# Start of the final gather from the expert output slots, the routing table entry it reads, and the schedule that folds the gathered rows into the result

A Trainium2 kernel in raw Bass, reviewed for correctness before it was run.

## The reference

~~~python
import numpy as np
import jax
import jax.numpy as jnp
def _softmax(x, axis=-1):
    return jax.nn.softmax(x, axis=axis)
def _gelu(x):
    return jax.nn.gelu(x, approximate=True)
def _silu(x):
    return jax.nn.silu(x)
def _sigmoid(x):
    return jax.nn.sigmoid(x)
def _layernorm(x, axis=-1, eps=1e-05):
    m = jnp.mean(x, axis=axis, keepdims=True)
    v = jnp.var(x, axis=axis, keepdims=True)
    return (x - m) / jnp.sqrt(v + eps)
def _scatter_add(tgt, idx, src, axis=0):
    return tgt.at[idx].add(src)
def _segment_sum(src, seg, n):
    return jax.ops.segment_sum(src, seg, n)
kernel_name = 'mk_xattn_ffn_d1_seqx_r4_1a51a3'
def setup_inputs(seed: int=0):
    np.random.seed(seed)
    _w = jnp.asarray
    def _rec_inputs():
        import jax
        import jax.numpy as jnp
        _rk = jax.random.key(seed)
        x = 7.22e-05 + 1 * jax.random.normal(jax.random.fold_in(_rk, 1), (4, 512, 512), jnp.float32)
        _lenS = 512 - jax.random.randint(jax.random.fold_in(_rk, 7), (4,), 0, max(1, 512 // 4) + 1, jnp.int32)
        _lenS2 = 512 - jax.random.randint(jax.random.fold_in(_rk, 8), (4,), 0, max(1, 512 // 4) + 1, jnp.int32)
        _ctx_2048P = jax.random.normal(jax.random.fold_in(_rk, 11), (4, 16, 512), jnp.float32)
        _ctx_2048c = jax.random.dirichlet(jax.random.fold_in(_rk, 511), 0.3 * jnp.ones((16,), jnp.float32), (4, 512))
        _ctx_2048t = jnp.einsum('bsk,bkd->bsd', _ctx_2048c, _ctx_2048P)
        _ctx_2048t = _ctx_2048t * jax.lax.rsqrt(jnp.mean(jnp.square(_ctx_2048t)) + 1e-12) * 0.953939
        ctx_2048 = 4.13588e-05 + 0.999923 * (_ctx_2048t + 0.3 * jax.random.normal(jax.random.fold_in(_rk, 611), (4, 512, 512), jnp.float32))
        return (x, ctx_2048)
    x, ctx_2048 = _rec_inputs()
    def _L0_xattn_setup():
        import jax, jax.numpy as jnp
        import numpy as np
        B, S, DIM, HD = (4, 256, 512, 128)
        H = DIM // HD
        GN_EPS = 0.001
        def _decay_masks(n_heads, seq_len):
            gam = 1.0 - 2.0 ** (-5.0 - jnp.arange(n_heads, dtype=jnp.float32))
            idx = jnp.arange(seq_len, dtype=jnp.float32)
            expo = idx[None, :] - idx[:, None]
            D = jnp.where(expo[None, :, :] <= 0, gam[:, None, None] ** expo[None, :, :], 0.0)
            return D / jnp.sqrt(D.sum(axis=-1))[:, None, :]
        key = jax.random.key(seed)
        ks = jax.random.split(key, 8)
        x = jax.random.normal(ks[0], (B, S, DIM), dtype=jnp.float32)
        k = jax.random.normal(ks[1], (B, S, DIM), dtype=jnp.float32)
        v = jax.random.normal(ks[2], (B, S, DIM), dtype=jnp.float32)
        Wh = jax.random.normal(ks[3], (H, HD, HD), dtype=jnp.float32) / np.sqrt(HD)
        wg_w = jax.random.normal(ks[4], (DIM, DIM), dtype=jnp.float32) / np.sqrt(DIM)
        wo_w = jax.random.normal(ks[5], (DIM, DIM), dtype=jnp.float32) / np.sqrt(DIM)
        gn_gamma = jnp.ones((DIM,), dtype=jnp.float32)
        gn_beta = jnp.zeros((DIM,), dtype=jnp.float32)
        return {'x': x, 'k': k, 'v': v, 'Wh': Wh, 'wg_w': wg_w, 'wo_w': wo_w, 'gn_gamma': gn_gamma, 'gn_beta': gn_beta}
    _L0_xattn_all = _L0_xattn_setup()
    _L0_xattn_in = {k: v for k, v in _L0_xattn_all.items() if k in ('Wh', 'wg_w', 'wo_w', 'gn_gamma', 'gn_beta')}
    del _L0_xattn_all
    def _L0_ffn_setup():
        import jax, jax.numpy as jnp
        import numpy as np
        DIM = 512
        INTER = 352
        E = 16
        TOPK = 4
        G = 4
        TOPK_G = 2
        N_SHARED = 2
        SHARED_INTER = N_SHARED * INTER
        ROUTE_SCALE = 1.0
        def _moe_forward(x, Wg, W1, W3, W2, Ws1, Ws3, Ws2):
            B, S, D = x.shape
            xt = x.reshape(-1, D)
            T = xt.shape[0]
            scores = jax.nn.softmax(xt @ Wg.T, axis=-1)
            sg = scores.reshape(T, G, E // G)
            group_scores = sg.max(axis=-1)
            gidx = jax.lax.top_k(group_scores, TOPK_G)[1]
            gmask = jax.nn.one_hot(gidx, G, dtype=jnp.float32).sum(axis=1) > 0
            masked = jnp.where(gmask[:, :, None], sg, -jnp.inf).reshape(T, E)
            topi = jax.lax.top_k(masked, TOPK)[1]
            weights = jnp.take_along_axis(scores, topi, axis=1) * ROUTE_SCALE
            combine = jnp.zeros((T, E), xt.dtype).at[jnp.arange(T)[:, None], topi].add(weights)
            h = jax.nn.silu(jnp.einsum('td,eid->eti', xt, W1)) * jnp.einsum('td,eid->eti', xt, W3)
            expert_out = jnp.einsum('eti,edi->etd', h, W2)
            y = jnp.einsum('etd,te->td', expert_out, combine)
            z = jax.nn.silu(xt @ Ws1.T) * (xt @ Ws3.T) @ Ws2.T
            return (y + z).reshape(B, S, D)
        key = jax.random.key(seed)
        ks = jax.random.split(key, 8)
        s = 0.02
        x = jax.random.normal(ks[0], (1, 512, DIM), dtype=jnp.float32)
        Wg = jax.random.normal(ks[1], (E, DIM), dtype=jnp.float32) * s
        W1 = jax.random.normal(ks[2], (E, INTER, DIM), dtype=jnp.float32) * s
        W3 = jax.random.normal(ks[3], (E, INTER, DIM), dtype=jnp.float32) * s
        W2 = jax.random.normal(ks[4], (E, DIM, INTER), dtype=jnp.float32) * s
        Ws1 = jax.random.normal(ks[5], (SHARED_INTER, DIM), dtype=jnp.float32) * s
        Ws3 = jax.random.normal(ks[6], (SHARED_INTER, DIM), dtype=jnp.float32) * s
        Ws2 = jax.random.normal(ks[7], (DIM, SHARED_INTER), dtype=jnp.float32) * s
        return {'x': x, 'Wg': Wg, 'W1': W1, 'W3': W3, 'W2': W2, 'Ws1': Ws1, 'Ws3': Ws3, 'Ws2': Ws2}
    _L0_ffn_all = _L0_ffn_setup()
    _L0_ffn_in = {k: v for k, v in _L0_ffn_all.items() if k in ('Wg', 'W1', 'W3', 'W2', 'Ws1', 'Ws3', 'Ws2')}
    del _L0_ffn_all
    return {'x': x, 'ctx_2048': ctx_2048, 'L0_xattn_Wh': _L0_xattn_in['Wh'], 'L0_xattn_wg_w': _L0_xattn_in['wg_w'], 'L0_xattn_wo_w': _L0_xattn_in['wo_w'], 'L0_xattn_gn_gamma': _L0_xattn_in['gn_gamma'], 'L0_xattn_gn_beta': _L0_xattn_in['gn_beta'], 'L0_ffn_Wg': _L0_ffn_in['Wg'], 'L0_ffn_W1': _L0_ffn_in['W1'], 'L0_ffn_W3': _L0_ffn_in['W3'], 'L0_ffn_W2': _L0_ffn_in['W2'], 'L0_ffn_Ws1': _L0_ffn_in['Ws1'], 'L0_ffn_Ws3': _L0_ffn_in['Ws3'], 'L0_ffn_Ws2': _L0_ffn_in['Ws2']}
def reference(x, ctx_2048, L0_xattn_Wh, L0_xattn_wg_w, L0_xattn_wo_w, L0_xattn_gn_gamma, L0_xattn_gn_beta, L0_ffn_Wg, L0_ffn_W1, L0_ffn_W3, L0_ffn_W2, L0_ffn_Ws1, L0_ffn_Ws3, L0_ffn_Ws2):
    import jax
    import jax.numpy as jnp
    def _L0_xattn_ref(x, k, v, Wh, wg_w, wo_w, gn_gamma, gn_beta):
        import jax, jax.numpy as jnp
        import numpy as np
        B, S, DIM, HD = (4, 256, 512, 128)
        H = DIM // HD
        GN_EPS = 0.001
        def _decay_masks(n_heads, seq_len):
            gam = 1.0 - 2.0 ** (-5.0 - jnp.arange(n_heads, dtype=jnp.float32))
            idx = jnp.arange(seq_len, dtype=jnp.float32)
            expo = idx[None, :] - idx[:, None]
            D = jnp.where(expo[None, :, :] <= 0, gam[:, None, None] ** expo[None, :, :], 0.0)
            return D / jnp.sqrt(D.sum(axis=-1))[:, None, :]
        b, s, dim = x.shape
        h, hd, _ = Wh.shape
        xh = x.reshape(b, s, h, hd)
        kh = k.reshape(b, s, h, hd)
        vh = v.reshape(b, s, h, hd)
        Q = jnp.einsum('bshd,hde->bshe', xh, Wh)
        K = jnp.einsum('bshd,hde->bshe', kh, Wh)
        V = jnp.einsum('bshd,hde->bshe', vh, Wh)
        scores = jnp.einsum('bshe,bthe->bhst', Q, K) / jnp.sqrt(jnp.float32(hd))
        Dn = _decay_masks(h, s)
        masked = scores * Dn[None, :, :, :]
        A = jnp.maximum(jnp.abs(masked.sum(axis=0)), 1.0)
        O = jnp.einsum('hst,bthe->bshe', A, V).reshape(b, s, dim)
        mu = O.mean(axis=-1, keepdims=True)
        var = O.var(axis=-1, keepdims=True)
        Y = (O - mu) / jnp.sqrt(var + GN_EPS) * gn_gamma + gn_beta
        W = jax.nn.relu(x @ wg_w)
        return W * Y @ wo_w
    def _L0_ffn_ref(x, Wg, W1, W3, W2, Ws1, Ws3, Ws2):
        import jax, jax.numpy as jnp
        import numpy as np
        DIM = 512
        INTER = 352
        E = 16
        TOPK = 4
        G = 4
        TOPK_G = 2
        N_SHARED = 2
        SHARED_INTER = N_SHARED * INTER
        ROUTE_SCALE = 1.0
        def _moe_forward(x, Wg, W1, W3, W2, Ws1, Ws3, Ws2):
            B, S, D = x.shape
            xt = x.reshape(-1, D)
            T = xt.shape[0]
            scores = jax.nn.softmax(xt @ Wg.T, axis=-1)
            sg = scores.reshape(T, G, E // G)
            group_scores = sg.max(axis=-1)
            gidx = jax.lax.top_k(group_scores, TOPK_G)[1]
            gmask = jax.nn.one_hot(gidx, G, dtype=jnp.float32).sum(axis=1) > 0
            masked = jnp.where(gmask[:, :, None], sg, -jnp.inf).reshape(T, E)
            topi = jax.lax.top_k(masked, TOPK)[1]
            weights = jnp.take_along_axis(scores, topi, axis=1) * ROUTE_SCALE
            combine = jnp.zeros((T, E), xt.dtype).at[jnp.arange(T)[:, None], topi].add(weights)
            h = jax.nn.silu(jnp.einsum('td,eid->eti', xt, W1)) * jnp.einsum('td,eid->eti', xt, W3)
            expert_out = jnp.einsum('eti,edi->etd', h, W2)
            y = jnp.einsum('etd,te->td', expert_out, combine)
            z = jax.nn.silu(xt @ Ws1.T) * (xt @ Ws3.T) @ Ws2.T
            return (y + z).reshape(B, S, D)
        return _moe_forward(x, Wg, W1, W3, W2, Ws1, Ws3, Ws2)
    x = x + _L0_xattn_ref(_layernorm(x, axis=-1), ctx_2048, ctx_2048, L0_xattn_Wh, L0_xattn_wg_w, L0_xattn_wo_w, L0_xattn_gn_gamma, L0_xattn_gn_beta)
    x = x + _L0_ffn_ref(_layernorm(x, axis=-1), L0_ffn_Wg, L0_ffn_W1, L0_ffn_W3, L0_ffn_W2, L0_ffn_Ws1, L0_ffn_Ws3, L0_ffn_Ws2)
    return x
_drawn_inputs = setup_inputs
def setup_inputs(seed=0):
    import zlib
    import numpy as np
    out = dict(_drawn_inputs(seed))
    spreads = {'L0_xattn_gn_gamma': (1.0, 0.2), 'L0_xattn_gn_beta': (0.0, 0.1)}
    factors = {'L0_ffn_Wg': 8.0,
     'L0_ffn_W1': 8.0,
     'L0_ffn_W3': 7.864,
     'L0_ffn_W2': 7.886,
     'L0_ffn_Ws1': 8.0,
     'L0_ffn_Ws3': 8.0,
     'L0_ffn_Ws2': 8.0}
    for name, (base, spread) in spreads.items():
        noise = np.random.default_rng([zlib.crc32(name.encode()), seed]).standard_normal(out[name].shape)
        drawn = base * np.exp(spread * noise) if base else spread * noise
        out[name] = jnp.asarray(drawn.astype(out[name].dtype))
    for name, factor in factors.items():
        out[name] = (out[name] * factor).astype(out[name].dtype)
    return out
~~~

## The kernel before

This version passed the check below.

Parts that the change does not touch are left out, as marked.

~~~python
from contextlib import ExitStack
import concourse.bass as bass
from concourse import mybir
ALU = mybir.AluOpType
ACT = mybir.ActivationFunctionType
F32 = mybir.dt.float32
F32R = mybir.dt.float32r
BF16 = mybir.dt.bfloat16
I32 = mybir.dt.int32
U32 = mybir.dt.uint32
AX = mybir.AxisListType.X
P = 128
B, S, D = 4, 512, 512
H, HD = 4, 128
KT = D // P
ST = S // P
Q = 32
NQ = P // Q
TOK = B * S
NT = TOK // P
E, G, TOPG, TOPK = 16, 4, 2, 4
EG = E // G
INTER = 352
IC = 3
N_SHARED = 2
XR = 4
XG = 4
GR = 4
NW = E + N_SHARED
W13 = KT * 2 * INTER
WCOL = W13 + IC * D
NR = TOK * TOPK // P + E
NRP = NR + 4
PIECE = WCOL // NT
LN_EPS, GN_EPS = 1e-5, 1e-3
OUT = -1e30
LAG, PACE = 3, 5
C_ID, C_EPS, C_REST = 0, 128, 130
C_UP, C_ONE = 130, 258
C_IOTA, C_CAP, C_LT, C_LG, C_TILE, C_KDEC = 386, 402, 418, 674, 690, 770
C_ALL = 786
HC_W, HC_WT = TOK, TOK + HD
HCOL = TOK + 2 * HD
AT_OFF = [0, 512, 896, 1152]
AT_COL = 1280
PART = 8
V_BANK = [1, 0, 2, 3]
def pipeline(eng, tiles, parts, ramp=2, ring=2, each_pass=None):
    most = max(a for a, _ in parts)
    least = min(a for a, _ in parts)
    lo = min(max(0, ramp - least), tiles)
    hi = max(lo, tiles - max(0, most))
    hi -= (hi - lo) % ring
    def peeled(s):
        for ahead, fn in parts:
            t = s + ahead
            if 0 <= t < tiles:
                fn(t, t % ring, t // ring)
    for s in range(-max(0, most), lo):
        peeled(s)
    if hi > lo:
        with eng.Fori(0, (hi - lo) // ring) as j:
            if each_pass:
                each_pass(j)
            for u in range(ring):
                for ahead, fn in parts:
                    t = lo + u + ahead
                    fn(ring * j + t, t % ring, j + t // ring)
    for s in range(hi, tiles - min(0, least)):
        peeled(s)
def stream(eng, phases, aheads, ring, ramp=2):
    most, least = max(aheads), min(aheads)
    starts = [sum(ph[0] for ph in phases[:i]) for i in range(len(phases) + 1)]
    def peeled(s):
        for i, ahead in enumerate(aheads):
            for p, (tiles, looped, fns, each_pass) in enumerate(phases):
                t = s + ahead - starts[p]
                if 0 <= t < tiles and fns[i]:
                    fns[i](t, t % ring, t // ring)
    at = -max(0, most)
    for p, (tiles, looped, fns, each_pass) in enumerate(phases):
        lo = starts[p] + min(max(0, ramp - least), tiles)
        hi = max(lo, starts[p] + tiles - max(0, most))
        hi = hi - (hi - lo) % ring if looped else lo
        while at < lo:
# ... lines 86 to 100 left out
def xattn_moe(nc, x, heads, wg, wo, gn, wr, wexp, tables, qdecay, out):
    outer = ExitStack()
    with outer:
        def psum(name, shape, dt):
            return outer.enter_context(nc.psum_tensor(name, shape, dt))
        def sem(name):
            return outer.enter_context(nc.semaphore(name))
        def keep(name, shape, dt):
            return outer.enter_context(nc.sbuf_tensor(name, shape, dt))
# ... lines 110 to 114 left out
        with ExitStack() as parts:
            q_hi = parts.enter_context(nc.sbuf_tensor("q_hi", [P, B, S], F32R))
            q_lo = parts.enter_context(nc.sbuf_tensor("q_lo", [P, B, S], F32R))
            parts.enter_context(nc.sbuf_tensor("raw_keep", [P, WCOL - 2 * B * S + KT * D], F32))
            v_lo = parts.enter_context(nc.sbuf_tensor("v_lo", [P, ST, B * HD], F32R))
# ... lines 120 to 123 left out
        with ExitStack() as front:
            wg_hi = front.enter_context(nc.sbuf_tensor("wg_hi", [P, KT, D], F32R))
            wg_lo = front.enter_context(nc.sbuf_tensor("wg_lo", [P, KT, D], F32R))
        with ExitStack() as early:
            def sb1(name, shape, dt):
                return early.enter_context(nc.sbuf_tensor(name, shape, dt))
# ... lines 130 to 132 left out
            with ExitStack() as parts:
                at_lo = parts.enter_context(nc.sbuf_tensor("at_lo", [P, AT_COL], F32R))
# ... lines 135 to 142 left out
        with ExitStack() as routing:
            routing.enter_context(nc.sbuf_tensor("whi_first", [P, WCOL], F32))
            def sb4(name, shape, dt):
                return routing.enter_context(nc.sbuf_tensor(name, shape, dt))
# ... lines 147 to 156 left out
        with ExitStack() as late:
            late.enter_context(nc.sbuf_tensor("heads_keep", [P, KT * D + B * S + 2 * HCOL + AT_COL + HD + H * S + B + 2 * D], F32))
            wo_hi = late.enter_context(nc.sbuf_tensor("wo_hi", [P, KT, D], F32R))
            wo_lo = late.enter_context(nc.sbuf_tensor("wo_lo", [P, KT, D], F32R))
# ... lines 161 to 163 left out
        with ExitStack() as front:
            xn_hi = front.enter_context(nc.sbuf_tensor("xn_hi", [P, 2, KT, P], F32R))
            xn_lo = front.enter_context(nc.sbuf_tensor("xn_lo", [P, 2, KT, P], F32R))
        with ExitStack() as mid:
            def sb2(name, shape, dt):
                return mid.enter_context(nc.sbuf_tensor(name, shape, dt))
# ... lines 170 to 178 left out
            st3 = sb2("st3", [P, NT, H, 6], F32)
            mv3 = sb2("mv3", [P, NT, 2], F32)
            sd3 = sb2("sd3", [P, 3, NT], F32)
            with ExitStack() as parts:
                ctx_hi = parts.enter_context(nc.sbuf_tensor("ctx_hi", [P, TOK], F32R))
                ctx_lo = parts.enter_context(nc.sbuf_tensor("ctx_lo", [P, TOK], F32R))
                at_hi = parts.enter_context(nc.sbuf_tensor("at_hi", [P, AT_COL], F32R))
            xr = sb2("xr", [P, XR, D], F32)
            xT = sb2("xT", [P, 2, KT, P], F32R)
            xT_lo = sb2("xT_lo", [P, 2, KT, P], F32R)
            xT2 = sb2("xT2", [P, 2, KT, P], F32)
        def sb3(name, shape, dt):
            return keep(name, shape, dt)
        xg = sb3("xg", [P, XG, D], F32)
        xhi = sb3("xhi", [P, 2, KT * P], F32R)
        xlo = sb3("xlo", [P, 2, KT * P], F32R)
        top8 = sb3("top8", [P, NT, 8], F32)
        top8f = sb3("top8f", [P, NT, 8], F32)
        score = sb3("score", [P, NT, E], F32)
        total = sb3("total", [P, 2, NT], F32)
        hx = sb3("hx", [P, IC * P], F32)
        hhi = sb3("hhi", [P, IC * P], F32R)
        hlo = sb3("hlo", [P, IC * P], F32R)
        sg = sb3("sg", [P, INTER], F32)
        ntile = sb3("ntile", [P, 2, E], F32)
        slotf = sb3("slotf", [P, NT * TOPK], F32)
        sloti = sb3("sloti", [P, NT * TOPK], I32)
        tabf = sb3("tabf", [1, NRP + E], F32)
        order = sb3("order", [1, NRP + E], I32)
        packf = sb3("packf", [1, NR // XG], F32)
        packed = sb3("packed", [1, NR // XG], I32)
        ecmp = sb3("ecmp", [1, NR, E], F32)
        ysb = sb3("ysb", [P, 2, D], F32)
        scat = sb3("scat", [P, XR, D], F32)
        wo_sb = raw[:, 1, 0:KT * D].rearrange("p (k n) -> p k n", k=KT)
        gate_gamma, gate_beta = head_in[:, 0, 2 * S:3 * S], head_in[:, 0, 3 * S:4 * S]
        gath = raw[:, :, :].rearrange("p a n -> p (a n)")[:, 0:GR * TOPK * D].rearrange("p (r k n) -> p r k n", r=GR, k=TOPK)
        ps = psum("ps", [P, 8, 512], F32)
        gate_d = nc.dram_tensor("gate_d", [TOK, D], F32, kind="Internal").ap()
        xn_d = nc.dram_tensor("xn_d", [TOK, D], F32, kind="Internal").ap()
        xslot_d = nc.dram_tensor("xslot_d", [NR * P, D], F32, kind="Internal").ap()
        yslot_d = nc.dram_tensor("yslot_d", [NR * P, D], F32, kind="Internal").ap()
        qdec_loaded = sem("qdec_loaded")
        c_loaded, t_loaded, w3_loaded = sem("c_loaded"), sem("t_loaded"), sem("w3_loaded")
        w1_loaded = [sem(f"w1_loaded{c}") for c in range(KT)]
        x_loaded = [sem(f"x_loaded{r}") for r in range(XR)]
        cbf_ready, zero_ready, zeroed = sem("cbf_ready"), sem("zero_ready"), sem("zeroed")
        s1_stats, s1_aggr, s1_std, s1_rstd, s1_xn = (sem(f"s1_{n}") for n in ("stats", "aggr", "std", "rstd", "xn"))
        s1_tr = sem("s1_tr")
        s1_xT, s1_xlo, s1_xnT = sem("s1_xT"), sem("s1_xlo"), sem("s1_xnT")
        wg_high, wg_low, warm = sem("wg_high"), sem("wg_low"), sem("warm")
        s1_mm = sem("s1_mm")
        s1_gate = sem("s1_gate")
        gate_stored = [sem(f"gate_stored{p}") for p in range(2)]
        head_loaded = [sem(f"head_loaded{p}") for p in range(2)]
        g_mm, g_ready, v_mm, v_ready, q_mm, q_ready = (sem(n) for n in ("g_mm", "g_ready", "v_mm", "v_ready", "q_mm", "q_ready"))
# ... lines 235 to 251 left out
        first_hi, first_lo, w_hi = (sem(n) for n in ("first_hi", "first_lo", "w_hi"))
        w13_ready, w2_ready = sem("w13_ready"), sem("w2_ready")
        xg_loaded = [sem(f"xg_loaded{r}") for r in range(XG)]
        x_tr = sem("x_tr")
        x_hi, x_lo = sem("x_hi"), sem("x_lo")
        mm1 = sem("mm1")
        silu, h_ready, h_tr, h_hi, h_lo, h_pad = (sem(n) for n in ("silu", "h_ready", "h_tr", "h_hi", "h_lo", "h_pad"))
        mm2 = sem("mm2")
        y_out = sem("y_out")
        y_stored = [sem(f"y_stored{p}") for p in range(2)]
        scat_loaded = [sem(f"scat_loaded{r}") for r in range(XR)]
        scattered = [sem(f"scattered{r}") for r in range(XR)]
# ... lines 264 to 266 left out
        block = outer.enter_context(nc.Block())
        def hold(eng, sem, value):
            if type(value) is not int:
                value = eng.snap(eng.to_reg(value))
# ... lines 271 to 275 left out
        def _(sp):
# ... lines 277 to 333 left out
            def store_y(t, r, turn):
                p = r % 2
                sp.wait_ge(y_out, 2 + NT + t + 1)
                sp.dma_start(rows(yslot_d, t), ysb[:, p, :]).then_inc(y_stored[p], 16)
            def store_out(t, r, turn):
                sp.wait_ge(y_out, 2 + NT + NR + t + 1)
# ... lines 340 to 353 left out
        def _(pool):
# ... lines 355 to 386 left out
            def first_gates():
                pool.wait_ge(gate_loaded[0], 16)
                pool.wait_ge(w3_loaded, 48)
                pool.wait_ge(s_mm, ST * (H - 1))
                pool.tensor_tensor(gate_gamma, gin[:, 0, :], gn_sb[:, 0, :], ALU.mult).then_inc(gate_affine, 1)
                pool.tensor_tensor(gate_beta, gin[:, 0, :], gn_sb[:, 1, :], ALU.mult).then_inc(gate_affine, 1)
                pool.sem_inc(o_gamma, 1)
                pool.sem_inc(o_beta, 1)
# ... lines 395 to 415 left out
            def split(o, p, half, before):
# ... lines 417 to 424 left out
                hold(pool, w_hi, 2 * o - 2)
                pool.tensor_tensor(wlo[:, p, down], raw[:, p, down], whi[:, p, down].bitcast(F32), ALU.subtract).then_inc(w2_ready, 1)
            def next_raw(o, p):
                hold(pool, w13_ready, o + 1)
                hold(pool, w2_ready, o + 1)
                pool.dma_start(raw[:, p, :], wexp[bass.ds(o + 2, 1), :, :].rearrange("a p n -> p (a n)")).then_inc(raw_loaded[p], 16)
            def affine(t, p, half):
                hold(pool, o_normed, t + 1)
                pool.tensor_tensor(o_sb[:, bass.ds(t, 1), :], o_sb[:, bass.ds(t, 1), :], gn_sb[:, 0:1, :], ALU.mult).then_inc(o_gamma, 1)
                hold(pool, o_gamma, t + 1)
                pool.tensor_tensor(o_sb[:, bass.ds(t, 1), :], o_sb[:, bass.ds(t, 1), :], gn_sb[:, 1:2, :], ALU.add).then_inc(o_beta, 1)
            def first_low(t):
                pool.wait_ge(first_hi, t + 1)
# ... lines 438 to 452 left out
            pool.wait_ge(first_lo, NT)
            pool.sem_inc(w2_ready, 1)
            pool.wait_ge(gated, NT)
            pool.memset(hx[:, :], 0.0).then_inc(h_pad, 1)
# ... lines 457 to 460 left out
            pool.wait_ge(rt_slots, 1)
            pool.wait_ge(zeroed, 16 * (NR // 8))
            for t in range(NT):
                if t == XR:
                    pool.wait_ge(rt_slots, 2)
                pool.wait_ge(mm1, 2 + (26 * t + 51) // 32)
                pool.wait_ge(scat_loaded[t % XR], 16 * (t // XR + 1))
                if t >= 2:
                    pool.wait_ge(scattered[(t - 2) % XR], 16 * TOPK * ((t - 2) // XR + 1))
                for k in range(TOPK):
                    pool.indirect_dma_start(
                        out=xslot_d, out_offset=bass.IndirectOffsetOnAxis(ap=sloti[:, t * TOPK + k:t * TOPK + k + 1], axis=0),
                        in_=scat[:, t % XR, :], in_offset=None).then_inc(scattered[t % XR], 16)
            pool.wait_ge(w13_ready, 2)
            pool.wait_ge(w2_ready, 2)
            pool.wait_ge(rt_done, 1)
            def tiles_through(o):
                return pool.value_load(order[0:1, bass.ds(o + NRP - 2, 1)], min_val=NT, max_val=NT + NR)
            def set_and_next(o, p, half):
                split(o + 2, p, half + 1, tiles_through(o + 2))
                if type(o) is int and o == 0:
                    pool.wait_ge(first_lo, 2 * NT)
                    pool.dma_start(raw[:, 1, :], wexp[3, :, :]).then_inc(raw_loaded[1], 16)
                next_raw(o + 2, p)
            pipeline(pool, NW - 4, [(0, set_and_next)])
            for o in range(NW - 2, NW):
                split(o, o % 2, o // 2, tiles_through(o))
            for p in range(2):
                pool.wait_ge(y_stored[p], 16 * (NR // 2))
            pool.wait_ge(w2_ready, NW)
            for t in range(NT):
                pool.wait_ge(mm1, 2 + NT + NR + (26 * t + 38) // 32)
                if t >= GR:
                    pool.wait_ge(comb, TOPK * (t - GR + 1))
                for k in range(TOPK):
                    pool.indirect_dma_start(
                        out=gath[:, t % GR, k, :], out_offset=None, in_=yslot_d,
                        in_offset=bass.IndirectOffsetOnAxis(ap=sloti[:, t * TOPK + k:t * TOPK + k + 1], axis=0)).then_inc(gathered[t % GR], 16)
        @block.scalar
        def _(act):
            act.sem_inc(s1_gate, 2)
            act.sem_inc(y_out, 2)
            act.wait_ge(zero_ready, 1)
            act.activation(sd3[:, 0, 0:1], zero[:, 0:1], ACT.Sqrt).then_inc(warm, 1)
            act.wait_ge(c_loaded, 16)
            def wg_split(ks):
                for k in ks:
                    act.wait_ge(w1_loaded[k], 16)
                    act.activation(wg_hi[:, k, :], wg_sb[:, k, :], ACT.Copy).then_inc(wg_high, 1)
            def std_1(t, p, half):
                act.wait_ge(s1_aggr, t + 1)
                act.activation(sd1[:, p, 0:1], mv1[:, p, 1:2], ACT.Sqrt, bias=const[:, C_EPS:C_EPS + 1]).then_inc(s1_std, 1)
                if type(t) is int and t == 0:
                    wg_split((0, 1))
            def evac_1(t, p, half):
                act.wait_ge(s1_tr, XR + t + 1)
                act.wait_ge(s1_mm, t + 1)
                act.activation(xn_hi[:, p, :, :], ps[:, p, :], ACT.Copy).then_inc(s1_xT, 1)
            def keep_1(t, p, half):
# ... lines 520 to 626 left out
            def silu_g(base):
                def fn(t, p, half):
                    act.wait_ge(mm1, 2 + base + t + 1)
                    act.wait_ge(h_ready, base + t)
                    act.activation(sg[:, :], ps[:, 2, 0:INTER], ACT.Silu).then_inc(silu, 1)
                return fn
            def x_high(base):
                def fn(t, p, half):
                    act.wait_ge(x_tr, XG + base + t + 1)
                    act.wait_ge(mm1, base + t + 1)
                    act.activation(xhi[:, p, :], ps[:, p, :], ACT.Copy).then_inc(x_hi, 1)
                return fn
# ... lines 639 to 666 left out
            def y_evac(t, p, half):
                act.wait_ge(mm2, NT + t + 1)
                if type(t) is not int or t >= 2:
                    act.wait_ge(y_stored[p], 16 * half)
                act.activation(ysb[:, p, :], ps[:, 5 + p, :], ACT.Copy).then_inc(y_out, 1)
            def x_high_on(t, p, half):
# ... lines 673 to 692 left out
        def _(pe):
# ... lines 694 to 731 left out
            def queries(h):
                pe.wait_ge(g_ready, h + 1)
                for b in range(B):
                    pe.wait_ge(q_ready, B * h + max(b - 1, 0))
                    pe.matmul(ps[:, 2 + b % 2, :], g_sb[:, :], xnT[:, h:h + 1, b * S:(b + 1) * S],
                              start=True, stop=True).then_inc(q_mm, 1)
# ... lines 738 to 746 left out
            def v_rows(h):
                pe.wait_ge(o_ready, max(ST * h - 1, 0))
                pe.wait_ge(sum_w, B * (h + 1))
                pe.matmul(ps[:, 6, :], ones, w_sum, start=True, stop=True).then_inc(sum_mm, 1)
            def scores(h):
# ... lines 752 to 754 left out
                for j in range(ST):
                    pe.wait_ge(s_abs, ST * h + max(j - 1, 0))
                    dst = ps[:, 4 + j % 2, 0:S - P * j]
                    for b in range(B):
# ... lines 759 to 770 left out
            def products(h, before_last=None):
# ... lines 772 to 774 left out
                for i in range(ST):
                    if before_last and i == ST - 1:
                        before_last()
                    pe.wait_ge(at_rest, ST * h + i + 1)
                    pe.wait_ge(o_ready, ST * h + max(i - 1, 0))
                    for j in range(i + 1):
                        blk = slice(AT_OFF[j] + (i - j) * P, AT_OFF[j] + (i - j + 1) * P)
# ... lines 782 to 838 left out
            def up(base, which, halves=(0, 1)):
                def fn(t, r, turn):
# ... lines 841 to 858 left out
                    if 1 in halves:
                        mm.then_inc(mm1, 1)
                return fn
            def first(t, place):
# ... lines 863 to 885 left out
            def down(base, which):
                def fn(t, r, turn):
# ... lines 888 to 890 left out
                    if base == NT and type(t) is int and t == NR - 1:
                        pe.wait_ge(y_out, base + t + 1)
                        pe.sem_inc(mm2, 1)
                        return
                    pe.wait_ge(w2_ready, need)
                    pe.wait_ge(y_out, base + t + 1)
                    for k in range(IC):
# ... lines 898 to 936 left out
        def _(dve):
            def norm_1(t, r, turn):
# ... lines 939 to 945 left out
                dve.wait_ge(s1_rstd, t + 1)
                dve.tensor_scalar(xq[:, r, :], xq[:, r, :], mv1[:, p, 0:1], sd1[:, p, 1:2], ALU.subtract, ALU.mult).then_inc(s1_xn, 1)
            def low_1(t, r, turn):
                p = r % 2
# ... lines 950 to 967 left out
            def queries(h):
                dve.wait_ge(s_mm, ST * h)
                for b in range(B):
                    dve.wait_ge(q_mm, B * h + b + 1)
                    dve.tensor_tensor(q_sb[:, b:b + 1, :], ps[:, 2 + b % 2:3 + b % 2, :], qdec[:, h:h + 1, :], ALU.mult).then_inc(q_ready, 1)
            def context_sum(h):
                dve.wait_ge(head_loaded[h % 2], 64 + 16 * (h // 2))
                dve.wait_ge(sum_w, B * h)
                dve.tensor_reduce(ctx_sum[:, :], head_in[:, h % 2, 0:TOK].rearrange("p (b s) -> p b s", b=B), AX, ALU.add).then_inc(sum_c, 1)
            def scores(h):
                for j in range(ST):
                    dve.wait_ge(s_abs, ST * h + j + 1)
                    blk = at_sb[:, AT_OFF[j]:AT_OFF[j] + S - P * j]
                    dve.tensor_scalar(blk, blk, 1.0, 0.0, ALU.subtract, ALU.max).then_inc(at_max, 1)
                    if j == 1 and h + 1 < H:
                        gram(h + 1)
            def products(h, i):
# ... lines 985 to 988 left out
                dve.tensor_tensor(o_sb[:, mine, h * HD:(h + 1) * HD], ps[:, 6 + i % 2, :].rearrange("p (b n) -> p b n", b=B),
                                  v_sum.rearrange("p (b n) -> p b n", b=B), ALU.add).then_inc(o_ready, 1)
            def statistics(h, i):
                dve.wait_ge(o_ready, ST * h + i + 1)
# ... lines 993 to 998 left out
            def rstd_o(i):
# ... lines 1000 to 1002 left out
                dve.wait_ge(o_inv, i + 1)
                dve.scalar_tensor_tensor(sd3[:, 2, mine], mv3[:, mine, 0], -1.0, sd3[:, 1, mine], ALU.mult, ALU.mult).then_inc(o_rstd, 1)
            def gate_o(t, p, half):
                dve.wait_ge(o_beta, t + 1)
                dve.wait_ge(gate_loaded[p], 16 * (half + 1))
                dve.tensor_tensor(o_sb[:, bass.ds(t, 1), :], gin[:, p:p + 1, :], o_sb[:, bass.ds(t, 1), :], ALU.mult).then_inc(gated, 1)
            def values_rest(h):
                for tt in range(ST):
                    dve.wait_ge(v_ready, ST * h + tt + 1)
                    dve.tensor_tensor(v_lo[:, tt, :], ps[:, V_BANK[tt], :], v_hi[:, tt, :].bitcast(F32), ALU.subtract).then_inc(v_rest, 1)
            def first_centred():
                dve.wait_ge(gate_affine, 2)
                dve.wait_ge(o_aggr, 1)
                dve.scalar_tensor_tensor(gin[:, 0, :], o_sb[:, 0, :], mv3[:, 0, 0:1], gate_gamma, ALU.subtract, ALU.mult).then_inc(o_gated, 1)
            def first_scaled():
                dve.wait_ge(o_rstd, 1)
                dve.wait_ge(o_gated, 1)
                dve.scalar_tensor_tensor(o_sb[:, 0, :], gin[:, 0, :], sd3[:, 1, 0:1], gate_beta, ALU.mult, ALU.add).then_inc(gated, 1)
            def a_low(t, r, turn):
                p, half = r % 2, 2 * turn + r // 2
# ... lines 1023 to 1075 left out
            def norm_x1(t, r, turn):
                p, half = r % 2, 2 * turn + r // 2
                dve.wait_ge(a_mm, t + 1)
                dve.wait_ge(x3_loaded[p], 16 * (half + 1))
                dve.tensor_tensor(x1[:, bass.ds(t, 1), :], ps[:, 2 + p:3 + p, :], xin[:, p:p + 1, :], ALU.add).then_inc(x1_ready, 1)
                hold(dve, x1_ready, t + 1)
                dve.bn_stats(st1[:, p, :], x1[:, bass.ds(t, 1), :]).then_inc(l_stats, 1)
                hold(dve, l_stats, t + 1)
                dve.bn_aggr(mv1[:, p, :], st1[:, p, :]).then_inc(l_aggr, 1)
            def norm_x2(t, r, turn):
# ... lines 1086 to 1093 left out
                dve.tensor_scalar(xr[:, r:r + 1, :], x1[:, bass.ds(t, 1), :], mv1[:, p, 0:1], sd1[:, p, 1:2],
                                  ALU.subtract, ALU.mult).then_inc(xn_ready, 1)
            steps = [0]
            def step(ins):
# ... lines 1098 to 1100 left out
            def h_mult(base):
                def fn(t, p, half):
                    dve.wait_ge(silu, base + t + 1)
                    dve.wait_ge(h_tr, base + t)
                    dve.tensor_tensor(hx[:, 0:INTER], ps[:, 3, 0:INTER], sg[:, :], ALU.mult).then_inc(h_ready, 1)
                return fn
            def x_turn(base):
# ... lines 1108 to 1125 left out
            def add_shared(base):
              def fn(t, r, turn):
                p = r % 2
                dve.wait_ge(mm2, base + t + 1)
                dve.tensor_tensor(x1[:, bass.ds(t, 1), :], x1[:, bass.ds(t, 1), :], ps[:, 5 + p:6 + p, :], ALU.add).then_inc(y_out, 1)
              return fn
            mine = gsc[:, :, :, None].to_broadcast([P, NT, G, G])
# ... lines 1133 to 1143 left out
            def r_beaten(q):
                dve.wait_ge(r_ready, PART * (q + 1))
                step(dve.tensor_reduce(flat(gsc, q), grouped(logits, q), AX, ALU.max))
                dve.tensor_tensor(beats[:, part(q), :].rearrange("p t (g o) -> p t g o", g=G), other[:, part(q), :, :], mine[:, part(q), :, :], ALU.is_gt)
                step(dve.tensor_tensor(ties[:, part(q), :].rearrange("p t (g o) -> p t g o", g=G), other[:, part(q), :, :], mine[:, part(q), :, :], ALU.is_equal))
                step(dve.tensor_tensor(ties[:, part(q), :], ties[:, part(q), :], const[:, None, C_LG:C_LG + G * G].to_broadcast([P, PART, G * G]), ALU.mult))
                step(dve.tensor_tensor(beats[:, part(q), :], beats[:, part(q), :], ties[:, part(q), :], ALU.add))
            def r_groups(q):
                step(dve.tensor_reduce(flat(gkeep, q), grouped(beats, q), AX, ALU.add))
                step(dve.tensor_scalar(gkeep[:, part(q), :], gkeep[:, part(q), :], TOPG - 0.5, OUT, ALU.is_gt, ALU.mult))
                step(dve.tensor_tensor(grouped(masked, q), grouped(logits, q), flat(gkeep, q)[:, :, None].to_broadcast([P, PART * G, EG]), ALU.add))
                for t in range(PART * q, PART * (q + 1)):
                    last = dve.max(top8[:, t, :], masked[:, t, :])
                step(last)
            def r_indices(q):
# ... lines 1159 to 1162 left out
            def r_experts(q):
                step(dve.tensor_tensor(hot[:, part(q), :, :], top8f[:, part(q), 0:TOPK, None].to_broadcast([P, PART, TOPK, E]),
                                       const[:, None, None, C_IOTA:C_IOTA + E].to_broadcast([P, PART, TOPK, E]), ALU.is_equal))
                step(dve.tensor_reduce(score[:, part(q), :], onehot[:, part(q), :].rearrange("p t (k e) -> p t e k", k=TOPK), AX, ALU.add))
                dve.tensor_copy(sel[:, PART * E * q:PART * E * (q + 1)], flat(score, q)).then_inc(rt_sel, 1)
            def r_places():
                dve.wait_ge(rt_mm, 1)
                step(dve.tensor_copy(ntile[:, 1, :], ps[:, 7, NT * E:(NT + 1) * E]))
                step(dve.tensor_tensor(tc, ntile[:, 1, :, None].to_broadcast([P, E, E]),
                                       const[:, None, C_CAP:C_CAP + E].to_broadcast([P, E, E]), ALU.is_gt))
                step(dve.tensor_reduce(ntile[:, 0, :], tc, AX, ALU.add))
                step(dve.tensor_tensor(tc, ntile[:, 0, None, :].to_broadcast([P, E, E]),
                                       const[:, C_LT:C_LT + E * E].rearrange("p (a b) -> p a b", a=E), ALU.mult))
                step(dve.tensor_reduce(ntile[:, 1, :], tc, AX, ALU.add))
                step(dve.scalar_tensor_tensor(slot[:, :].rearrange("p (t e) -> p t e", t=NT), ntile[:, 1, None, :].to_broadcast([P, NT, E]),
                                              float(P), ps[:, 7, 0:NT * E].rearrange("p (t e) -> p t e", t=NT), ALU.mult, ALU.add))
            def r_slots(a, b):
                step(dve.tensor_tensor(pick[:, a:b, :].rearrange("p t (k e) -> p t k e", k=TOPK), hot[:, a:b, :, :],
                                       slot[:, a * E:b * E].rearrange("p (t e) -> p t e", e=E)[:, :, None, :].to_broadcast([P, b - a, TOPK, E]),
                                       ALU.mult))
                step(dve.tensor_reduce(slotf[:, a * TOPK:b * TOPK], pick[:, a:b, :].rearrange("p t (k e) -> p (t k) e", k=TOPK), AX, ALU.add))
                dve.tensor_copy(sloti[:, a * TOPK:b * TOPK], slotf[:, a * TOPK:b * TOPK]).then_inc(rt_slots, 1)
            def r_shifted():
                first = top8[:, :, 0:1]
                step(dve.tensor_tensor(score[:, :, :], logits[:, :, :], first.to_broadcast([P, NT, E]), ALU.subtract))
                dve.tensor_tensor(top8f[:, :, 0:TOPK], top8[:, :, 0:TOPK], first.to_broadcast([P, NT, TOPK]), ALU.subtract).then_inc(rt_low, 1)
            def r_weights():
                dve.wait_ge(rt_exp, 2)
                step(dve.tensor_reduce(total[:, 0, :], score[:, :, :], AX, ALU.add))
                step(dve.reciprocal(total[:, 1, :], total[:, 0, :]))
                step(dve.tensor_tensor(top8[:, :, 0:TOPK], top8f[:, :, 0:TOPK], total[:, 1, :, None].to_broadcast([P, NT, TOPK]), ALU.mult))
            def r_tables():
                step(dve.tensor_tensor(ntile[0:1, 0, :], ntile[0:1, 0, :], ntile[0:1, 1, :], ALU.add))
                step(dve.tensor_tensor(ecmp[:, :, :], ntile[0:1, 0, None, :].to_broadcast([1, NR, E]),
                                       const[0:1, C_TILE:C_TILE + NR, None].to_broadcast([1, NR, E]), ALU.is_le))
                step(dve.tensor_reduce(tabf[:, 0:NR], ecmp[:, :, :], AX, ALU.add))
                step(dve.tensor_scalar(tabf[:, 0:NR], tabf[:, 0:NR], float(E - 1), 2.0, ALU.min, ALU.add))
                step(dve.tensor_scalar(tabf[:, NRP:NRP + E], ntile[0:1, 1, :], float(NT), None, ALU.add))
                step(dve.memset(tabf[:, NR:NRP], 0.0))
            def r_packed():
                step(dve.tensor_copy(order[:, :], tabf[:, :]))
                n = NR // XG
                entry = [tabf[:, i:i + XG * (n - 1) + 1:XG] for i in range(2, 2 + XG)]
                step(dve.scalar_tensor_tensor(packf[:, :], entry[3], 32.0, entry[2], ALU.mult, ALU.add))
                step(dve.scalar_tensor_tensor(packf[:, :], packf[:, :], 32.0, entry[1], ALU.mult, ALU.add))
                step(dve.scalar_tensor_tensor(packf[:, :], packf[:, :], 32.0, entry[0], ALU.mult, ALU.add))
                dve.tensor_copy(packed[:, :], packf[:, :]).then_inc(rt_done, 1)
            def route_1(t, r, turn):
                if type(t) is int and t == 1:
                    r_places()
            def route_2(t, r, turn):
                if type(t) is not int or not 1 <= t < 7:
                    return
                if t == 1:
                    r_slots(0, XR)
                    x_low(0)(2, 2, 0)
                    x_turn(0)(3, 3, 0)
                if t == 2:
                    r_slots(XR, NT)
                if t == 3:
                    r_tables()
                if t == 4:
                    r_packed()
                if t == 5:
                    r_shifted()
                if t == 6:
                    r_weights()
# ... lines 1230 to 1240 left out
            def second_set(t, r, turn):
# ... lines 1242 to 1244 left out
                if type(t) is int and t == NT - 3:
                    dve.wait_ge(first_lo, 2 * NT)
                    dve.sem_inc(w13_ready, 1)
                    dve.sem_inc(w2_ready, 1)
            def x_turn_on(t, r, turn):
                if type(t) is not int or t >= XG:
# ... lines 1251 to 1268 left out
                if s == 14:
                    x_low(0)(0, 0, 0)
                if s == 15:
                    r_indices(0)
                if s == 16:
                    x_turn(0)(1, 1, 0)
                    r_experts(0)
                    x_low(0)(1, 1, 0)
            pipeline(dve, NT, [(2, gate_ahead), (1, low_on), (0, stats_late), (0, norm_x1), (-1, norm_x2), (-3, between)], ramp=NT, ring=XR)
            r_beaten(1)
            dve.wait_ge(h_pad, 1)
            h_mult(0)(0, 0, 0)
            r_groups(1)
            r_indices(1)
            r_experts(1)
            h_low(0)(0, 0, 0)
            x_turn(0)(2, 2, 0)
            issued = {"comb": 0, "y_out": 2 + NT + NR}
            def add_last(t, r, turn):
                p = r % 2
                dve.wait_ge(mm2, NT + NR + t + 1)
                if issued["comb"]:
                    dve.wait_ge(comb, issued["comb"])
                dve.tensor_tensor(x1[:, t:t + 1, :], x1[:, t:t + 1, :], ps[:, 5 + p:6 + p, :], ALU.add).then_inc(y_out, 1)
                issued["y_out"] += 1
            def combine(quarter):
                def fn(s, r, turn):
                    begin, end = (max(0, min(TOPK * NT, ((4 * u + v) - 4 * LAG) * PACE // 4)) for u, v in ((s, quarter), (s, quarter + 1)))
                    for n in range(begin, end):
                        t, k = n // TOPK, n % TOPK
                        if k == 0:
                            dve.wait_ge(gathered[t % GR], 16 * TOPK * (t // GR + 1))
                        dve.wait_ge(y_out, issued["y_out"])
                        if n:
                            dve.wait_ge(comb, n)
                        dve.scalar_tensor_tensor(x1[:, t:t + 1, :], gath[:, t % GR, k:k + 1, :], top8[:, t:t + 1, k],
                                                 x1[:, t:t + 1, :], ALU.mult, ALU.add).then_inc(comb, 1)
                        issued["comb"] += 1
                return fn
            pipeline(dve, NT, [(2, x_turn_on), (1, x_low_on), (0, route_1), (0, h_mult_on), (0, route_2), (-1, add_shared(0)), (0, h_low_on),
                               (0, second_set), (0, expert_rows)], ramp=11, ring=XG)
            stream(dve, [(NR, True, (x_turn_r, None, x_low_r, None, h_mult(NT), None, None, h_low(NT), None), None),
                         (NT, False, (x_turn(NT + NR), combine(0), x_low(NT + NR), combine(1), h_mult(NT + NR), add_last, combine(2),
                                      h_low(NT + NR), combine(3)), None)], (2, 0, 1, 0, 0, -1, 0, 0, 0), XG)
def constants():
    import numpy as np
    c = np.zeros((P, C_ALL), np.float32)
    r = np.arange(P)
    c[:, C_ID:C_ID + P] = np.eye(P)
    c[:, C_UP:C_UP + P] = r[:, None] < r[None, :]
    c[:, C_ONE:C_ONE + P] = 1.0
    e = np.arange(E)
    c[:, C_IOTA:C_IOTA + E] = e
    c[:, C_CAP:C_CAP + E] = P * e
    c[:, C_LT:C_LT + E * E] = (e[None, :] < e[:, None]).reshape(-1)
# ... lines 1324 to 1333 left out
def kernel(**inputs):
# ... lines 1335 to 1361 left out
    aps = [nc.dram_tensor(n, a.shape, mybir.dt.from_np(a.dtype), kind="ExternalInput").ap() for n, a in arrays.items()]
    out = nc.dram_tensor("y_out", (B, S, D), F32, kind="ExternalOutput").ap()
# ... lines 1364 to 1367 left out
~~~

## The change

The gather of routed expert outputs used to wait until all 80 slot tiles were stored and the last shared pass had begun. Now the routing code computes how many tiles really hold tokens and writes a store-semaphore threshold, eight times that count plus eight, as one extra entry of the integer table. GpSimd loads the entry, waits only for those stores and spaces its first gathers by their own completions. The Vector engine then begins combining after one step of the last pass instead of three, at 9/8 of a piece per quarter rather than the former pace, so more of the gather is hidden.

~~~diff
--- before.py
+++ after.py
@@ -33,9 +33,9 @@
 NRP = NR + 4
 PIECE = WCOL // NT
 LN_EPS, GN_EPS = 1e-5, 1e-3
 OUT = -1e30
-LAG, PACE = 3, 5
+LAG, PACE = 1, 9
 C_ID, C_EPS, C_REST = 0, 128, 130
 C_UP, C_ONE = 130, 258
 C_IOTA, C_CAP, C_LT, C_LG, C_TILE, C_KDEC = 386, 402, 418, 674, 690, 770
 C_ALL = 786
@@ -202,10 +202,10 @@
         sg = sb3("sg", [P, INTER], F32)
         ntile = sb3("ntile", [P, 2, E], F32)
         slotf = sb3("slotf", [P, NT * TOPK], F32)
         sloti = sb3("sloti", [P, NT * TOPK], I32)
-        tabf = sb3("tabf", [1, NRP + E], F32)
-        order = sb3("order", [1, NRP + E], I32)
+        tabf = sb3("tabf", [1, NRP + E + 1], F32)
+        order = sb3("order", [1, NRP + E + 1], I32)
         packf = sb3("packf", [1, NR // XG], F32)
         packed = sb3("packed", [1, NR // XG], I32)
         ecmp = sb3("ecmp", [1, NR, E], F32)
         ysb = sb3("ysb", [P, 2, D], F32)
@@ -484,13 +484,15 @@
                 next_raw(o + 2, p)
             pipeline(pool, NW - 4, [(0, set_and_next)])
             for o in range(NW - 2, NW):
                 split(o, o % 2, o // 2, tiles_through(o))
+            pool.wait_ge(w2_ready, NW)
+            stored = pool.value_load(order[0:1, NRP + E:NRP + E + 1], min_val=8 * (NT * TOPK) + 8, max_val=16 * (NR // 2))
             for p in range(2):
-                pool.wait_ge(y_stored[p], 16 * (NR // 2))
-            pool.wait_ge(w2_ready, NW)
+                hold(pool, y_stored[p], stored)
             for t in range(NT):
-                pool.wait_ge(mm1, 2 + NT + NR + (26 * t + 38) // 32)
+                if 1 <= t < GR:
+                    pool.wait_ge(gathered[t - 1], 16 * TOPK)
                 if t >= GR:
                     pool.wait_ge(comb, TOPK * (t - GR + 1))
                 for k in range(TOPK):
                     pool.indirect_dma_start(
@@ -1198,8 +1200,9 @@
                 step(dve.tensor_reduce(tabf[:, 0:NR], ecmp[:, :, :], AX, ALU.add))
                 step(dve.tensor_scalar(tabf[:, 0:NR], tabf[:, 0:NR], float(E - 1), 2.0, ALU.min, ALU.add))
                 step(dve.tensor_scalar(tabf[:, NRP:NRP + E], ntile[0:1, 1, :], float(NT), None, ALU.add))
                 step(dve.memset(tabf[:, NR:NRP], 0.0))
+                step(dve.tensor_scalar(tabf[:, NRP + E:NRP + E + 1], ntile[0:1, 0, E - 1:E], 8.0, 8.0, ALU.mult, ALU.add))
             def r_packed():
                 step(dve.tensor_copy(order[:, :], tabf[:, :]))
                 n = NR // XG
                 entry = [tabf[:, i:i + XG * (n - 1) + 1:XG] for i in range(2, 2 + XG)]
@@ -1292,9 +1295,9 @@
                 dve.tensor_tensor(x1[:, t:t + 1, :], x1[:, t:t + 1, :], ps[:, 5 + p:6 + p, :], ALU.add).then_inc(y_out, 1)
                 issued["y_out"] += 1
             def combine(quarter):
                 def fn(s, r, turn):
-                    begin, end = (max(0, min(TOPK * NT, ((4 * u + v) - 4 * LAG) * PACE // 4)) for u, v in ((s, quarter), (s, quarter + 1)))
+                    begin, end = (max(0, min(TOPK * NT, ((4 * u + v) - 4 * LAG) * PACE // 8)) for u, v in ((s, quarter), (s, quarter + 1)))
                     for n in range(begin, end):
                         t, k = n // TOPK, n % TOPK
                         if k == 0:
                             dve.wait_ge(gathered[t % GR], 16 * TOPK * (t // GR + 1))
~~~

## The check

The check is the build for the chip, then a run in the instruction-level simulator with its race detector on. The run must end, and the outputs must be finite and agree with the reference within bounds. The ways it can end:

A. it passes
B. a data race: two accesses to the same memory (SBUF, PSUM or DRAM) that nothing orders, a PSUM bank conflict among them
C. a semaphore race: a wait that different increments can meet, or an increment or clear that is not ordered with a wait and can change what the wait sees
D. deadlock or hang: instructions wait on each other for ever, whether the build finds the cycle, the simulator stops, or the run times out
E. NaN or inf turns up in an output or on the way
F. wrong values: finite, but they differ from the reference by more than the check allows
G. a read of memory that was never written or still holds another tile's data, or an access out of bounds
H. the build refuses the kernel: no space, an operand or instruction that the hardware rules do not allow, or a check of the builder such as low-precision accumulation
I. the chip stops the program with an error

## The review, before the run

Sizes: NT = 16, NR = 80, NRP = 84, GR = 4. U is the number of tiles holding tokens.

**Threshold.** After the first step of `r_tables`, `ntile[0:1, 0, E-1]` is the end of the last expert, so it equals U. There are 8192 assignments over 16 experts, so U lies in 64..79. The value 8U+8 lies in 520..640, which are exactly the bounds of the `value_load`.
- U odd: each parity needs (U+1)/2 stores. That covers tiles 0..U, and for U = 79 it is all 40 per parity, which is reachable.
- U even: 8U covers every used tile. 8U+8 falls inside the next store and is at most 632 of 640.

A threshold inside one DMA's sixteen increments is normally dangerous. Here `y_evac` holds `act.wait_ge(y_stored[p], 16 * half)`, so only one store per parity is in flight. Every earlier store has fully landed before the next begins.

**Rows of yslot_d.** Stores of padding tiles may still run while gathers read. Slots are start·128 + rank, so gathered rows are below 128·U and the bytes are disjoint. The remaining doubt is whether the detector takes the whole `in_=yslot_d` as read. The unchanged scatters keep several `out=xslot_d` writes in flight together and passed, which argues for actual rows.

**gath over raw.** `gath` covers 8192 of the 8704 columns of `raw`. Its last old readers are GpSimd's high splits and subtractions. The last subtraction follows `hold(pool, w_hi, 2 * o - 2)`, which is 32 for o = 17. Its increment is awaited by `pool.wait_ge(w2_ready, NW)`.

The removed `mm1` wait also implied, through PE, that the up half of set 17 was ready. That half appears to be an earlier GpSimd instruction, in lines left out, and then its completion precedes the one awaited. The Vector code already leans on in-order completion, for instance in the `dve.max` run closed by `step(last)`.

**Reuse of gath slots.** For t ≥ 4, `pool.wait_ge(comb, TOPK * (t - GR + 1))` is unchanged. The new `gathered[t - 1]` waits of 64 come before any second-turn increment of those semaphores.

**Combine counts.** (4·1−4)·9//8 = 0, so piece 0 is issued at s = 1, quarter 0. At s = 15, quarter 0, the end is 57·9//8 = 64. The ranges join, so all 64 pieces are issued once. Every tile finishes combining earlier than under the old schedule, so the output stores gain no later dependency.

**Ordering on x1.** `combine` waits on issued `y_out` and on `comb` n. `add_last` waits on issued `comb`. Adding before or after `add_last` changes only rounding. At s = 1 the wait is `y_out` ≥ 98, and only the evacuation of tile 79 can supply the last count, since `add_last(0)` comes later in the same program.

**Deadlock.** The earliest block is now the Vector engine at s = 1. By then it has issued `h_low` for tile 80, `x_low` for 81 and `x_turn` for 83. The down step for tile 79 needs `y_out` ≥ 96, and its evacuation needs the store of tile 77. Nothing visible on that path needs later Vector work, even with U = 79. GpSimd finishes split 17 before it blocks.

**Table.** Column 100 of `tabf` is written under `step` before `order[:, :]` copies all 101 columns, and `rt_done` is awaited before the load. Values are small integers, exact in fp32. Old indices do not move.

**Layout.** The two one-element widenings may shift `packf`, `packed`, `ecmp`, `ysb` and `scat` by a few bytes over older tensors' space. A new overlap or lack of space is possible but unlikely.

Least trusted: the gather beside the padding stores on `yslot_d`, together with the mid-DMA threshold for even U.

A 76%, B 9%, C 5%, D 4%, E 1%, F 1%, G 1%, H 2%, I 1%

Forecast: A

## The result

The version failed with a semaphore race.

~~~text
SemaphoreRace: Pool (I-1677) waits for semaphore $221 y_stored0 >= 584, which can be met part-way through SP (I-640) (incremented it to 544), SP (I-562) (incremented it to 560), SP (I-640) (incremented it to 576), SP (I-686) (incremented it to 592): on hardware the wait may pass before all of it has landed.
~~~

## The repair

A later version passed the same check. Against the failing version:

~~~diff
--- before.py
+++ after.py
@@ -480,19 +480,19 @@
                 split(o + 2, p, half + 1, tiles_through(o + 2))
                 if type(o) is int and o == 0:
                     pool.wait_ge(first_lo, 2 * NT)
                     pool.dma_start(raw[:, 1, :], wexp[3, :, :]).then_inc(raw_loaded[1], 16)
                 next_raw(o + 2, p)
             pipeline(pool, NW - 4, [(0, set_and_next)])
             for o in range(NW - 2, NW):
                 split(o, o % 2, o // 2, tiles_through(o))
             pool.wait_ge(w2_ready, NW)
-            stored = pool.value_load(order[0:1, NRP + E:NRP + E + 1], min_val=8 * (NT * TOPK) + 8, max_val=16 * (NR // 2))
+            stored = pool.value_load(order[0:1, NRP + E:NRP + E + 1], min_val=8 * NT * TOPK, max_val=16 * (NR // 2))
             for p in range(2):
                 hold(pool, y_stored[p], stored)
             for t in range(NT):
                 if 1 <= t < GR:
                     pool.wait_ge(gathered[t - 1], 16 * TOPK)
                 if t >= GR:
                     pool.wait_ge(comb, TOPK * (t - GR + 1))
                 for k in range(TOPK):
                     pool.indirect_dma_start(
@@ -1195,19 +1195,20 @@
                 step(dve.tensor_tensor(top8[:, :, 0:TOPK], top8f[:, :, 0:TOPK], total[:, 1, :, None].to_broadcast([P, NT, TOPK]), ALU.mult))
             def r_tables():
                 step(dve.tensor_tensor(ntile[0:1, 0, :], ntile[0:1, 0, :], ntile[0:1, 1, :], ALU.add))
                 step(dve.tensor_tensor(ecmp[:, :, :], ntile[0:1, 0, None, :].to_broadcast([1, NR, E]),
                                        const[0:1, C_TILE:C_TILE + NR, None].to_broadcast([1, NR, E]), ALU.is_le))
                 step(dve.tensor_reduce(tabf[:, 0:NR], ecmp[:, :, :], AX, ALU.add))
                 step(dve.tensor_scalar(tabf[:, 0:NR], tabf[:, 0:NR], float(E - 1), 2.0, ALU.min, ALU.add))
                 step(dve.tensor_scalar(tabf[:, NRP:NRP + E], ntile[0:1, 1, :], float(NT), None, ALU.add))
                 step(dve.memset(tabf[:, NR:NRP], 0.0))
-                step(dve.tensor_scalar(tabf[:, NRP + E:NRP + E + 1], ntile[0:1, 0, E - 1:E], 8.0, 8.0, ALU.mult, ALU.add))
+                step(dve.tensor_scalar(ecmp[:, 0:NR // 2, 0], const[0:1, C_TILE:C_TILE + NR:2], ntile[0:1, 0, E - 1:E], 16.0, ALU.is_lt, ALU.mult))
+                step(dve.tensor_reduce(tabf[:, NRP + E:NRP + E + 1], ecmp[:, 0:NR // 2, 0], AX, ALU.add))
             def r_packed():
                 step(dve.tensor_copy(order[:, :], tabf[:, :]))
                 n = NR // XG
                 entry = [tabf[:, i:i + XG * (n - 1) + 1:XG] for i in range(2, 2 + XG)]
                 step(dve.scalar_tensor_tensor(packf[:, :], entry[3], 32.0, entry[2], ALU.mult, ALU.add))
                 step(dve.scalar_tensor_tensor(packf[:, :], packf[:, :], 32.0, entry[1], ALU.mult, ALU.add))
                 step(dve.scalar_tensor_tensor(packf[:, :], packf[:, :], 32.0, entry[0], ALU.mult, ALU.add))
                 dve.tensor_copy(packed[:, :], packf[:, :]).then_inc(rt_done, 1)
             def route_1(t, r, turn):
~~~

## Which parts matter

Each of these was run through the same check:

- only the part of the repair at lines 489 to 489 (from `stored = pool.value_load(order[0:1, NRP + E:NRP + E + 1], min_val=8 * `) of the failing version: failed with a semaphore race, as before
- only the part of the repair at lines 1204 to 1204 (from `step(dve.tensor_scalar(tabf[:, NRP + E:NRP + E + 1], ntile[0:1, 0, E -`) of the failing version: passed the check

## Why

The fault is the threshold that GpSimd loads and waits for on `y_stored[p]`. The routing code computes it with `ntile[0:1, 0, E - 1:E], 8.0, 8.0, ALU.mult, ALU.add`, which is 8U+8, where U is the number of slot tiles that hold tokens. Each `store_y` adds 16 to the semaphore of its parity. So 8U+8 is a multiple of 16 only when U is odd. When U is even it falls exactly half-way through one store's increments.

The tool reports a wait for `y_stored0 >= 584`. Solving 8U+8 = 584 gives U = 72, which is even. Tiles 0..71 contain 36 tiles of parity 0, and their stores bring the semaphore to 576. The wait asks for 8 more. Only the 37th store of that parity, the one that raises the count to 592, can supply them. By `p = r % 2` and one store per tile, that is tile 72, a padding tile. The wait can therefore pass with that store only partly landed, and the message says exactly this: "which can be met part-way through".

The message also names the increments to 544, 560 and 576. Why the checker lists these as well is not settled. The visible code orders them through ACT's `act.wait_ge(y_stored[p], 16 * half)`. The arithmetic on 576 and 592 is enough for the fault without them.

The repair replaces the formula. It compares the even entries of the tile list, `const[0:1, C_TILE:C_TILE + NR:2]`, with U, multiplies each hit by 16 and sums them. If those entries are the tile indices (the lines that fill them are left out), the sum is 16·ceil(U/2). For U = 72 it is 576. For odd U it equals the old value, for example 592 for U = 73. The threshold now always ends a whole store, for every U. That removes the cause rather than hiding it. The count is also the right one: for parity 0 it covers exactly the used tiles, and for parity 1 with odd U it covers one store more.

The part runs confirm this. The change at line 1204 alone passed. The change at line 489, which lowers `min_val` from 520 to 512, failed alone as before. It is not part of the cure for this run, where the loaded value is 576. It matters only for U = 64, where the new formula gives 512, below the old bound. No run shown is known to reach that case.

The other changes play no part in this failure: `LAG, PACE`, the divisor in `combine`, the `gathered[t - 1]` waits, the dropped `mm1` wait and the extra table column. The later version keeps them all and passes.

## On a chip

Probably no wrong values here: by ACT's `act.wait_ge(y_stored[p], 16 * half)` every earlier store of the parity has landed before the next is issued, and the half-landed store is a padding tile whose rows the gather does not name. That rests on reading the visible code and no run on a chip is shown; the Trainium skill's "DMA: Bandwidth & Descriptors" does say that a count short of the full 16 does not tell which bytes have landed, so without that ACT wait the same threshold could expose stale rows.

## The review in hindsight

The review found the spot and then argued it away. It wrote "U even: 8U covers every used tile. 8U+8 falls inside the next store", and then "A threshold inside one DMA's sixteen increments is normally dangerous." It closed the point with the `y_evac` wait: "Every earlier store has fully landed before the next begins." It named the place again as least trusted, yet gave C 5% and forecast A.

The step that went wrong was to answer a different question. The `y_evac` argument bears on whether the needed bytes have landed. The semaphore check asks whether a wait can be met part-way through an increment, and the review's own arithmetic had already answered yes for every even U. It assumed without checking that a harmless partial count would be accepted.

The code gave this away before any run. The lower bound in the load, `8 * (NT * TOPK) + 8`, is 520, which is 32.5 stores, and the replaced wait `16 * (NR // 2)` was a whole number of stores. With U free in 64..79, half of its values give a threshold that is not a multiple of 16. That is far more than a 5% risk.

Its other closures, including the reuse of `gath` slots, the combine counts and the deadlock trace, agree with the repaired version, which keeps that code and passes.

## What to carry to other kernels

When a constant wait on a DMA semaphore becomes a computed one, check that every value the formula can take is a multiple of the 16 that each DMA adds. Try both parities of a count that is split over two semaphores: 8U+8 is a whole number of stores only for odd U, while 16·ceil(U/2) always is. An argument that the needed bytes have landed anyway does not close a wait that ends inside an increment. When the formula changes, recompute the declared bounds of the loaded value too.
